# Ternary weight quantisation moved wholly to the vector engine, with one negative-mask buffer, three ternary buffers, and a reordered vector schedule in the dense phase

A Trainium2 kernel in raw Bass, reviewed for correctness before it was run.

## The reference

~~~python
import numpy as np
import jax
import jax.numpy as jnp
def _softmax(x, axis=-1):
    return jax.nn.softmax(x, axis=axis)
def _gelu(x):
    return jax.nn.gelu(x, approximate=True)
def _silu(x):
    return jax.nn.silu(x)
def _sigmoid(x):
    return jax.nn.sigmoid(x)
def _layernorm(x, axis=-1, eps=1e-05):
    m = jnp.mean(x, axis=axis, keepdims=True)
    v = jnp.var(x, axis=axis, keepdims=True)
    return (x - m) / jnp.sqrt(v + eps)
def _scatter_add(tgt, idx, src, axis=0):
    return tgt.at[idx].add(src)
def _segment_sum(src, seg, n):
    return jax.ops.segment_sum(src, seg, n)
kernel_name = 'mk_perceiver_d1_seqx_r2_9a9650'
def setup_inputs(seed: int=0):
    np.random.seed(seed)
    _w = jnp.asarray
    def _rec_inputs():
        import jax
        import jax.numpy as jnp
        _rk = jax.random.key(seed)
        x = -0.0003929 + 0.9999 * jax.random.normal(jax.random.fold_in(_rk, 1), (16, 64, 512), jnp.float32)
        _lenS = 64 - jax.random.randint(jax.random.fold_in(_rk, 7), (16,), 0, max(1, 64 // 4) + 1, jnp.int32)
        _lenS2 = 1601 - jax.random.randint(jax.random.fold_in(_rk, 8), (16,), 0, max(1, 1601 // 4) + 1, jnp.int32)
        _ctx_768P = jax.random.normal(jax.random.fold_in(_rk, 11), (16, 16, 384), jnp.float32)
        _ctx_768c = jax.random.dirichlet(jax.random.fold_in(_rk, 511), 0.3 * jnp.ones((16,), jnp.float32), (16, 1601))
        _ctx_768t = jnp.einsum('bsk,bkd->bsd', _ctx_768c, _ctx_768P)
        _ctx_768t = _ctx_768t * jax.lax.rsqrt(jnp.mean(jnp.square(_ctx_768t)) + 1e-12) * 0.953939
        ctx_768 = -7.36909e-05 + 0.999899 * (_ctx_768t + 0.3 * jax.random.normal(jax.random.fold_in(_rk, 611), (16, 1601, 384), jnp.float32))
        return (x, ctx_768)
    x, ctx_768 = _rec_inputs()
    def _L0_xattn_setup():
        import jax, jax.numpy as jnp
        import numpy as np
        EPS = 1e-05
        def layernorm(x, g, b):
            mu = jnp.mean(x, axis=-1, keepdims=True)
            var = jnp.mean(jnp.square(x - mu), axis=-1, keepdims=True)
            return (x - mu) * jax.lax.rsqrt(var + EPS) * g + b
        key = jax.random.key(seed)
        ks = jax.random.split(key, 12)
        B, L1, L2 = (8, 1024, 1024)
        D1, D2, E = (512, 384, 512)
        s1, s2, se = (D1 ** (-0.5), D2 ** (-0.5), E ** (-0.5))
        return {'modality1': jax.random.normal(ks[0], (B, L1, D1), jnp.float32), 'modality2': jax.random.normal(ks[1], (B, L2, D2), jnp.float32), 'ln1_g': jnp.ones((D1,), jnp.float32), 'ln1_b': jnp.zeros((D1,), jnp.float32), 'ln2_g': jnp.ones((D2,), jnp.float32), 'ln2_b': jnp.zeros((D2,), jnp.float32), 'Wq': jax.random.normal(ks[2], (D1, E), jnp.float32) * s1, 'bq': jax.random.normal(ks[3], (E,), jnp.float32) * 0.01, 'Wk': jax.random.normal(ks[4], (D2, E), jnp.float32) * s2, 'bk': jax.random.normal(ks[5], (E,), jnp.float32) * 0.01, 'Wv': jax.random.normal(ks[6], (D2, E), jnp.float32) * s2, 'bv': jax.random.normal(ks[7], (E,), jnp.float32) * 0.01, 'Wo': jax.random.normal(ks[8], (E, D1), jnp.float32) * se, 'bo': jax.random.normal(ks[9], (D1,), jnp.float32) * 0.01}
    _L0_xattn_all = _L0_xattn_setup()
    _L0_xattn_in = {k: v for k, v in _L0_xattn_all.items() if k in ('ln1_g', 'ln1_b', 'ln2_g', 'ln2_b', 'Wq', 'bq', 'Wk', 'bk', 'Wv', 'bv', 'Wo', 'bo')}
    del _L0_xattn_all
    def _L0_attn_setup():
        import jax, jax.numpy as jnp
        import numpy as np
        import math
        B, L, HID, H = (4, 512, 512, 16)
        DH = HID // H
        MAX_SEQ = 512
        key = jax.random.key(seed)
        ks = jax.random.split(key, 6)
        s = 0.02
        return {'x': jax.random.normal(ks[0], (B, L, HID), jnp.float32), 'Wq': jax.random.normal(ks[1], (HID, HID), jnp.float32) * s, 'bq': jnp.zeros((HID,), jnp.float32), 'Wk': jax.random.normal(ks[2], (HID, HID), jnp.float32) * s, 'bk': jnp.zeros((HID,), jnp.float32), 'Wv': jax.random.normal(ks[3], (HID, HID), jnp.float32) * s, 'bv': jnp.zeros((HID,), jnp.float32), 'Wo': jax.random.normal(ks[4], (HID, HID), jnp.float32) * s, 'bo': jnp.zeros((HID,), jnp.float32), 'rel_emb': jax.random.normal(ks[5], (2 * MAX_SEQ - 1, DH), jnp.float32) * s}
    _L0_attn_all = _L0_attn_setup()
    _L0_attn_in = {k: v for k, v in _L0_attn_all.items() if k in ('Wq', 'bq', 'Wk', 'bk', 'Wv', 'bv', 'Wo', 'bo', 'rel_emb')}
    del _L0_attn_all
    def _L0_ffn_setup():
        import jax, jax.numpy as jnp
        import numpy as np
        EMB = 512
        FF = 4 * EMB
        def _ternary(w):
            scale = jnp.maximum(jnp.mean(jnp.abs(w)), 1e-08)
            w_t = jnp.clip(jnp.round(w / scale), -1.0, 1.0)
            return w + jax.lax.stop_gradient(w_t - w)
        key = jax.random.key(seed)
        kx, k1, k2, kb1, kb2 = jax.random.split(key, 5)
        x = jax.random.normal(kx, (4, 1024, EMB), dtype=jnp.float32)
        lim1 = 1.0 / np.sqrt(EMB)
        lim2 = 1.0 / np.sqrt(FF)
        W1 = jax.random.uniform(k1, (FF, EMB), jnp.float32, -lim1, lim1)
        b1 = jax.random.uniform(kb1, (FF,), jnp.float32, -lim1, lim1)
        W2 = jax.random.uniform(k2, (EMB, FF), jnp.float32, -lim2, lim2)
        b2 = jax.random.uniform(kb2, (EMB,), jnp.float32, -lim2, lim2)
        return {'x': x, 'W1': W1, 'b1': b1, 'W2': W2, 'b2': b2}
    _L0_ffn_all = _L0_ffn_setup()
    _L0_ffn_in = {k: v for k, v in _L0_ffn_all.items() if k in ('W1', 'b1', 'W2', 'b2')}
    del _L0_ffn_all
    return {'x': x, 'ctx_768': ctx_768, 'L0_xattn_ln1_g': _L0_xattn_in['ln1_g'], 'L0_xattn_ln1_b': _L0_xattn_in['ln1_b'], 'L0_xattn_ln2_g': _L0_xattn_in['ln2_g'], 'L0_xattn_ln2_b': _L0_xattn_in['ln2_b'], 'L0_xattn_Wq': _L0_xattn_in['Wq'], 'L0_xattn_bq': _L0_xattn_in['bq'], 'L0_xattn_Wk': _L0_xattn_in['Wk'], 'L0_xattn_bk': _L0_xattn_in['bk'], 'L0_xattn_Wv': _L0_xattn_in['Wv'], 'L0_xattn_bv': _L0_xattn_in['bv'], 'L0_xattn_Wo': _L0_xattn_in['Wo'], 'L0_xattn_bo': _L0_xattn_in['bo'], 'L0_attn_Wq': _L0_attn_in['Wq'], 'L0_attn_bq': _L0_attn_in['bq'], 'L0_attn_Wk': _L0_attn_in['Wk'], 'L0_attn_bk': _L0_attn_in['bk'], 'L0_attn_Wv': _L0_attn_in['Wv'], 'L0_attn_bv': _L0_attn_in['bv'], 'L0_attn_Wo': _L0_attn_in['Wo'], 'L0_attn_bo': _L0_attn_in['bo'], 'L0_attn_rel_emb': _L0_attn_in['rel_emb'], 'L0_ffn_W1': _L0_ffn_in['W1'], 'L0_ffn_b1': _L0_ffn_in['b1'], 'L0_ffn_W2': _L0_ffn_in['W2'], 'L0_ffn_b2': _L0_ffn_in['b2']}
def reference(x, ctx_768, L0_xattn_ln1_g, L0_xattn_ln1_b, L0_xattn_ln2_g, L0_xattn_ln2_b, L0_xattn_Wq, L0_xattn_bq, L0_xattn_Wk, L0_xattn_bk, L0_xattn_Wv, L0_xattn_bv, L0_xattn_Wo, L0_xattn_bo, L0_attn_Wq, L0_attn_bq, L0_attn_Wk, L0_attn_bk, L0_attn_Wv, L0_attn_bv, L0_attn_Wo, L0_attn_bo, L0_attn_rel_emb, L0_ffn_W1, L0_ffn_b1, L0_ffn_W2, L0_ffn_b2):
    import jax
    import jax.numpy as jnp
    def _L0_xattn_ref(modality1, modality2, ln1_g, ln1_b, ln2_g, ln2_b, Wq, bq, Wk, bk, Wv, bv, Wo, bo):
        import jax, jax.numpy as jnp
        import numpy as np
        EPS = 1e-05
        def layernorm(x, g, b):
            mu = jnp.mean(x, axis=-1, keepdims=True)
            var = jnp.mean(jnp.square(x - mu), axis=-1, keepdims=True)
            return (x - mu) * jax.lax.rsqrt(var + EPS) * g + b
        E = Wq.shape[1]
        scaling = E ** (-0.5)
        x1 = layernorm(modality1, ln1_g, ln1_b)
        x2 = layernorm(modality2, ln2_g, ln2_b)
        q = x1 @ Wq + bq
        k = x2 @ Wk + bk
        v = x2 @ Wv + bv
        scores = jnp.einsum('bqe,bke->bqk', q, k) * scaling
        attn = jax.nn.softmax(scores, axis=-1)
        ctx = jnp.einsum('bqk,bke->bqe', attn, v)
        return ctx @ Wo + bo
    def _L0_attn_ref(x, Wq, bq, Wk, bk, Wv, bv, Wo, bo, rel_emb):
        import jax, jax.numpy as jnp
        import numpy as np
        import math
        B, L, HID, H = (4, 512, 512, 16)
        DH = HID // H
        MAX_SEQ = 512
        b, l, hid = x.shape
        dh = rel_emb.shape[1]
        h = hid // dh
        max_seq = (rel_emb.shape[0] + 1) // 2
        def heads(y):
            return y.reshape(b, l, h, dh).transpose(0, 2, 1, 3)
        q = heads(x @ Wq + bq)
        k = heads(x @ Wk + bk)
        v = heads(x @ Wv + bv)
        scores = jnp.einsum('bhid,bhjd->bhij', q, k) / math.sqrt(dh)
        scores = jnp.clip(scores, -100000.0, 100000.0)
        pos_idx = jnp.arange(l)[:, None] - jnp.arange(l)[None, :] + max_seq - 1
        rel_pos = rel_emb[pos_idx]
        scores = scores + jnp.einsum('bhid,ijd->bhij', q, rel_pos)
        attn = jax.nn.softmax(scores, axis=-1)
        attn = attn / (attn.sum(axis=-1, keepdims=True) + 1e-08)
        ctx = jnp.einsum('bhij,bhjd->bhid', attn, v)
        ctx = ctx.transpose(0, 2, 1, 3).reshape(b, l, hid)
        return ctx @ Wo + bo
    def _L0_ffn_ref(x, W1, b1, W2, b2):
        import jax, jax.numpy as jnp
        import numpy as np
        EMB = 512
        FF = 4 * EMB
        def _ternary(w):
            scale = jnp.maximum(jnp.mean(jnp.abs(w)), 1e-08)
            w_t = jnp.clip(jnp.round(w / scale), -1.0, 1.0)
            return w + jax.lax.stop_gradient(w_t - w)
        h = jnp.einsum('bsd,fd->bsf', x, _ternary(W1)) + b1
        h = jax.nn.gelu(h, approximate=False)
        out = jnp.einsum('bsf,df->bsd', h, _ternary(W2)) + b2
        return out
    x = x + _L0_xattn_ref(_layernorm(x, axis=-1), ctx_768, L0_xattn_ln1_g, L0_xattn_ln1_b, L0_xattn_ln2_g, L0_xattn_ln2_b, L0_xattn_Wq, L0_xattn_bq, L0_xattn_Wk, L0_xattn_bk, L0_xattn_Wv, L0_xattn_bv, L0_xattn_Wo, L0_xattn_bo)
    x = x + _L0_attn_ref(_layernorm(x, axis=-1), L0_attn_Wq, L0_attn_bq, L0_attn_Wk, L0_attn_bk, L0_attn_Wv, L0_attn_bv, L0_attn_Wo, L0_attn_bo, L0_attn_rel_emb)
    x = x + _L0_ffn_ref(_layernorm(x, axis=-1), L0_ffn_W1, L0_ffn_b1, L0_ffn_W2, L0_ffn_b2)
    return x
_drawn_inputs = setup_inputs
def setup_inputs(seed=0):
    import zlib
    import numpy as np
    out = dict(_drawn_inputs(seed))
    spreads = {'L0_xattn_ln1_g': (1.0, 0.2),
     'L0_xattn_ln1_b': (0.0, 0.621),
     'L0_xattn_ln2_g': (1.0, 0.2),
     'L0_xattn_ln2_b': (0.0, 0.1),
     'L0_attn_bq': (0.0, 0.8),
     'L0_attn_bk': (0.0, 2.0),
     'L0_attn_bv': (0.0, 0.1),
     'L0_attn_bo': (0.0, 0.1)}
    factors = {'L0_xattn_bq': 37.261,
     'L0_xattn_bk': 64.0,
     'L0_xattn_bv': 7.594,
     'L0_xattn_bo': 7.241,
     'L0_attn_Wq': 8.0,
     'L0_attn_Wk': 8.0,
     'L0_attn_rel_emb': 8.0,
     'L0_ffn_b1': 50.597,
     'L0_ffn_b2': 64.0}
    for name, (base, spread) in spreads.items():
        noise = np.random.default_rng([zlib.crc32(name.encode()), seed]).standard_normal(out[name].shape)
        drawn = base * np.exp(spread * noise) if base else spread * noise
        out[name] = jnp.asarray(drawn.astype(out[name].dtype))
    for name, factor in factors.items():
        out[name] = (out[name] * factor).astype(out[name].dtype)
    return out
~~~

## The kernel before

This version passed the check below.

Parts that the change does not touch are left out, as marked.

~~~python
from contextlib import ExitStack
import concourse.bass as bass
from concourse import mybir
F32 = mybir.dt.float32
F16 = mybir.dt.float16
BF16 = mybir.dt.bfloat16
ALU = mybir.AluOpType
ACT = mybir.ActivationFunctionType
AX = mybir.AxisListType
P = 128
def build_program(nc, A, out, dump=None):
    B, L, D = A["x"].shape
    _, S, DC = A["ctx_768"].shape
    E = A["L0_xattn_Wq"].shape[1]
    ROWS = B * L
    NT = ROWS // P
    KD, KC, KE = D // P, DC // P, E // P
    FT = S // P
    TAIL = S - FT * P
    NJ = FT + 1
    GROUPS = [range(0, 4), range(4, 9), range(9, NJ)]
    NG = len(GROUPS)
    GROUP_OF = {j: g for g, js in enumerate(GROUPS) for j in js}
    BANKT = 512 // L
    SCALE = float(E) ** -0.5
    EPS = 1e-5
    ctx = ExitStack()
    with ctx:
        def sb(name, shape, dt=F32, stack=ctx):
            return stack.enter_context(nc.sbuf_tensor(name, shape, dt))
        def sem(name):
            return ctx.enter_context(nc.semaphore(name))
        bank = [ctx.enter_context(nc.psum_tensor(f"bank{i}", [P, 512], F32)) for i in range(2)]
        scores_ps = [ctx.enter_context(nc.psum_tensor(f"scores_ps{i}", [P, 1024], F32)) for i in range(2)]
        u_ps = ctx.enter_context(nc.psum_tensor("u_ps", [P, 512], F32))
        max_ps = ctx.enter_context(nc.psum_tensor("max_ps", [P, 512], F32))
# ... lines 37 to 42 left out
        VEC = {}
# ... lines 44 to 49 left out
        NVEC = rows
# ... lines 51 to 63 left out
        AREA = 173 * 1024 + 288
# ... lines 65 to 86 left out
        DENSE_KEPT = at
# ... lines 88 to 96 left out
        F = A["L0_ffn_b1"].shape[0]
        KF = F // P
        H = D // A["L0_attn_rel_emb"].shape[1]
        DH = D // H
        HC = P // DH
        HP = H // 2
        REL = 2 * L
        MAXP = (A["L0_attn_rel_emb"].shape[0] + 1) // 2
# ... lines 105 to 111 left out
        DENSE_BIG = at
        WPIECE = 4 * F // 4
# ... lines 114 to 119 left out
        NPART = 3
        a_all, at = carve(at, [P, B, NPART * KC + 1, L], BF16)
        raw = pair([P, NJ, DC])
        y, _ = carve(at - NJ * DC * 4, [P, NT, D])
        xh, xl = [None, None], [None, None]
        for i in range(2):
            xh[i], at = carve(at, [P, NJ, DC], F16)
            xl[i], at = carve(at, [P, NJ, DC], F16)
        xT = pair([P, 2, KC, P], F16)
        st = pair([P, NJ, 6])
        mv = pair([P, NJ, 2])
# ... lines 131 to 134 left out
        pf = pair([P, NJ, L])
        ph = pair([P, NJ, L], F16)
        pl = pair([P, NJ, L], F16)
        mxa, at = carve(at, [P, L])
        mxb, at = carve(at, [P, L])
# ... lines 140 to 148 left out
        assert at <= DENSE_KEPT
        at = DENSE_BIG
        w1T, at = carve(at, [P, KD, F], F16)
        w2T, at = carve(at, [P, KF, D], F16)
        c2T, at = carve(at, [P, KC, P])
        yn, at = carve(at, [P, D])
        yT, at = carve(at, [P, KD, P])
        q2T, at = carve(at, [P, KD, P])
        kbd, at = carve(at, [P, KD, 2, HC, L])
        vbd, at = carve(at, [P, HP, 2, 2, DH])
        anti_f, _ = carve(at, [P, P])
        gs, at = carve(at, [P, H, REL])
        rsk, at = carve(at, [P, H, L])
        early_wraw = [carve(at + i * WPIECE * 4, [P, WPIECE])[0] for i in range(2)]
        ssb, at = carve(at, [P, H, L])
        psb, at = carve(at, [P, H, L])
        ptT, at = carve(at, [P, HP, P])
        ctxT, at = carve(at, [P, KD, P])
        zn, at = carve(at, [P, D])
        zh, at = carve(at, [P, KD, P], F16)
        zl, at = carve(at, [P, KD, P], F16)
        wneg, wter = [None, None], [None, None]
        for i in range(2):
            wneg[i], _ = carve(at + 8192 * i, [P, WPIECE], F16)
            wter[i], _ = carve(at + 8192 * i + 4096, [P, WPIECE], F16)
        gf, at = carve(at, [P, KF, P])
        gh, at = carve(at, [P, KF, P], F16)
        gl, at = carve(at, [P, KF, P], F16)
        xb2, at = carve(at, [P, D])
        ot, at = carve(at, [P, D])
        xc, at = carve(at, [P, D])
        zc, at = carve(at, [P, D])
        wraw = [None, None]
        for i in range(2):
            wraw[i], at = carve(at, [P, WPIECE])
        wraw += early_wraw
        def sm(a, n=1):
            return small[:, a:a + n]
        STAT1, MV1, VE1, RS1, STAT2, MV2, VE2, RS2 = 0, 6, 8, 9, 10, 16, 18, 19
        WSUM, WSCALE, WTHR, WNTHR, BMAX, FS, FINV, BEXP = 20, 28, 30, 32, 39, 40, 41, 42
        ksc = sm(48, KD)
        skew = nc.dram_tensor("skew", (P, H * REL), F32, kind="Internal").ap()
        ws, wr, ww = bank[0], bank[1], max_ps
        gbank = [scores_ps[1][:, 0:512], scores_ps[1][:, 512:1024]]
        names = """consts_ready ident_ready vec_loaded vec_T vec_ready wq_loaded wk_loaded
            ln_stat ln_aggr ln_var ln_rstd ln_done xT_ready yT_out prep_ps prep_out uc_ready a_fp32 a_part
            xvo_loaded wo_ps wo_out sel_ready raw_tail_zero bn_done aggr_done var_ready negmu_ready rstd_ready nb_ready xn_done hi_ready lo_ready
            tp_ready evac_done score_done max_a max_b max_tail max_all maxT_ready maxq_ready maxbc_ready maxbc_copied
            sub_done exp_done ph_ready pl_ready pv_done rz_ready c_ready out_stored
            dense_loaded rows_loaded abv_loaded zeros_done rel_ps rel_step ab_step wsum_done wthr_ready neg_done ter_done turned_w_ps turned_w
            small_done
            c2_ready o_ps o_taken yT_ps yT_taken q2_ps q2_taken k2_ps k2_taken v2_ps v2_taken
# ... lines 201 to 207 left out
        wsum_loaded = [sem(f"wsum_loaded{i}") for i in range(4)]
        wraw_loaded = [sem(f"wraw_loaded{i}") for i in range(4)]
        acur_loaded = [sem(f"acur_loaded{u}") for u in range(2)]
        ctx_in = A["ctx_768"]
        NAF = NPART * (KC + 1)
        tb = [scores_ps[0][:, 0:512], scores_ps[0][:, 512:1024], scores_ps[1][:, 0:512], scores_ps[1][:, 512:1024]]
        xb3 = [bank[0], bank[1], max_ps]
        OUT_WKT = KE
        OUT_WQT = OUT_WKT + KE
        OUT_S = OUT_WQT + KE
        OUT_T = OUT_S + KE
        OUT_QK = OUT_T + KD
        OUT_UC = OUT_QK + 1
        OUT_C = OUT_UC + 1
        XVO_TURNED, XVO_ROW = KE, KE + KC + 1
        WO_OUT = KE
        XVO_EARLY = KE + 2
        EXTRA = {0: ("fold", 0, tb[2], ("a_fp32", KC + 1)),
# ... lines 226 to 231 left out
        FBANK = [wr, ww, wr, ww]
        TURN_AT = [{"k": [0], "relative": [1], "values": [2, 3]},
                   {"scores": [4], "xattn_o": [5], "y_turn": [6], "q": [7], "k": [8], "relative": [9], "att_turn": [10, 11],
                    "values": [12], "att_values": [13], "att_o": [14, 15]}]
        W_BUF = [0, 1, 2, 3, 0, 1, 0, 1]
        W_BEFORE = {4: 0, 5: 1, 6: 4, 7: 5}
        NW = 8
# ... lines 239 to 248 left out
        PV_AT = {j: (2, [j + 5]) for j in range(8)}
        PV_AT |= {9: (1, [0, 1]), 10: (1, [2]), 11: (1, [3]), 12: (1, [4])}
        def back(k, u, d):
            return (k, u) if d == 0 else back(*before(k, u), d - 1)
        def at_least(eng, semaphore, value):
            if not (isinstance(value, int) and value <= 0):
                eng.wait_ge(semaphore, value)
# ... lines 256 to 274 left out
        def _(sp):
# ... lines 276 to 279 left out
            for t in range(NT):
                sp.dma_start(x_sb[:, t, :], A["x"].rearrange("b l d -> (b l) d")[t * P:(t + 1) * P, :]).then_inc(x_loaded[t // (NT // 2)], 16)
            def load_group(n, u, g):
                full = ctx_in[n, 0:FT * P, :] if isinstance(n, int) else ctx_in[bass.ds(n, 1), 0:FT * P, :].squeeze(0)
# ... lines 284 to 293 left out
            sp.dma_start(xwo, A["L0_xattn_Wo"].rearrange("(c p) e -> p c e", p=P)).then_inc(s["xvo_loaded"], 16)
            sp.wait_ge(s["xT_ready"], NT)
            for g in range(NG):
                load_group(1, 1, g)
# ... lines 298 to 302 left out
            load_a(1, 1)
            def load_next(k, u, between=None):
                for g in range(NG):
                    wait_alone(sp, s["lo_ready"], NJ * 2 * k + NJ * u + GROUPS[g][-1] + 1)
# ... lines 307 to 332 left out
            load_next(1, 1)
            sp.wait_ge(s["wsum_done"], NW)
            for dst, key in ((awq, "attn_Wq"), (awk, "attn_Wk"), (awv, "attn_Wv"), (awo, "attn_Wo")):
                sp.dma_start(dst, A["L0_" + key].rearrange("(c p) e -> p c e", p=P)).then_inc(s["dense_loaded"], 16)
# ... lines 337 to 340 left out
            def load_w(i):
                if i in W_BEFORE:
                    sp.wait_ge(s["ter_done"], W_BEFORE[i] + 1)
                src = w_piece(i)
                sp.dma_start(wraw[W_BUF[i]].rearrange("p (c e) -> p c e", c=src.shape[1]), src).then_inc(wraw_loaded[W_BUF[i]], 16)
            for i in range(4):
                load_w(i)
# ... lines 348 to 360 left out
            def store(t):
                wait_alone(sp, s["out_ready"], t + 1)
                sp.dma_start(out_rows[rows(t), :], ot).then_inc(s["stored"], 16)
            def dense(t, c1, c2, c3):
                if c1:
                    skew_store(t)
# ... lines 367 to 372 left out
            run_dense(sp, dense)
            sp.wait_ge(s["stored"], 16 * NT)
        @block.gpsimd
        def _(pool):
# ... lines 377 to 386 left out
            for i in range(4):
                sl = slice(NT // 2 * (i % 2), NT // 2 * (i % 2 + 1))
                pool.wait_ge(s["ln_var"], i + 1)
                pool.tensor_tensor(ln_r[:, sl], ln_ve[:, sl], minus_half[:, 0:NT // 2], ALU.pow).then_inc(s["ln_rstd"], 1)
            def rstd(k, u, g):
                n = 2 * k + u
# ... lines 393 to 403 left out
            def p_low(k, u):
                n = 2 * k + u
                pool.wait_ge(s["ph_ready"], n + 1)
                pool.tensor_tensor(pl[u][:, :, :], pf[u][:, :, :], ph[u][:, :, :], ALU.subtract).then_inc(s["pl_ready"], 1)
            def step(k, u, first=False, last=False):
                for j in range(NJ):
                    low_part(k, u, j)
                    if j == 0:
                        rstd(k, u, 1)
                    if j == 4:
                        rstd(k, u, 2)
                    if j == 8 and not last:
                        rstd(*after(k, u), 0)
                    if j == 10 and not first:
                        p_low(*before(k, u))
            rstd(0, 0, 0)
            step(0, 0, first=True)
            step(0, 1)
            with pool.Fori(1, B // 2 - 1) as k:
                step(k, 0)
                step(k, 1)
            step(B // 2 - 1, 0)
            step(B // 2 - 1, 1, last=True)
            p_low(B // 2 - 1, 1)
            def pw(a, b, t, var, done):
                pool.wait_ge(s[var], t + 1)
                pool.tensor_tensor(sm(b), sm(a), minus_half[:, 0:1], ALU.pow).then_inc(s[done], 1)
            pool.wait_ge(s["c_ready"], B)
            pool.affine_select(out=anti_f[:, :], in_=ones_f[:, :], compare_op=ALU.is_equal, fill=0.0, base=-(P - 1),
                               pattern=[[1, P]], channel_multiplier=1).then_inc(s["rel_step"], 1)
            pool.wait_ge(s["rel_step"], 1)
            pool.wait_ge(s["rows_loaded"], 16 * (HC + 3))
            pool.tensor_tensor(xbo, xbo, xvo_bias, ALU.add).then_inc(s["xb_ready"], 1)
            pool.wait_ge(s["xb_ready"], 1)
            def with_bias(ts):
                for t in ts:
                    pool.tensor_tensor(x_sb[:, t, :], x_sb[:, t, :], xbo, ALU.add).then_inc(s["xb_ready"], 1)
            def negative(i):
                pool.wait_ge(s["wthr_ready"], 2)
                pool.wait_ge(wraw_loaded[W_BUF[i]], 16 * (W_BUF[:i + 1].count(W_BUF[i])))
                at_least(pool, s["ter_done"], i - 1)
                pool.tensor_scalar(wneg[i % 2], wraw[W_BUF[i]], sm(WNTHR + i // 4), None, ALU.is_lt).then_inc(s["neg_done"], 1)
            with_bias([0])
            pool.memset(kbd, 0.0).then_inc(s["zeros_done"], 1)
            pool.memset(vbd, 0.0).then_inc(s["zeros_done"], 1)
            def dense(t, c1, c2, c3):
                if c1:
                    pw(VE1, RS1, t, "va1", "rs1")
                if isinstance(t, int) and t == 0:
                    for i in range(4):
                        negative(i)
                    with_bias(range(1, NT))
                if isinstance(t, int) and t == 1:
                    for i in range(4, NW):
                        negative(i)
                if c2:
                    pw(VE2, RS2, t - 1, "va2", "rs2")
                    pool.wait_ge(s["ao_taken"], t)
                    at_least(pool, s["out_ready"], t - 1)
                    pool.tensor_tensor(xb2, zc, fb2, ALU.add).then_inc(s["xb2_ready"], 1)
            run_dense(pool, dense)
        @block.scalar
        def _(act):
            act.wait_ge(s["ident_ready"], 1)
            act.copy(ident_h[:, :], ident_f[:, :]).then_inc(s["ident_ready"], 1)
            act.copy(ones_h[:, :], ones_f[:, :]).then_inc(s["ident_ready"], 1)
            act.wait_ge(s["vec_ready"], 2)
            for e in range(KE):
                act.wait_ge(s["prep_ps"], e + 1)
                act.copy(wkT[:, e, 0:DC], tb[e][:, 0:DC]).then_inc(s["prep_out"], 1)
            for e in range(KE):
                act.wait_ge(s["prep_ps"], KE + e + 1)
                act.copy(wqT[:, e, :], tb[e]).then_inc(s["prep_out"], 1)
            act.wait_ge(s["prep_ps"], 2 * KE + 2)
            for e in range(KE):
                act.activation(wkT[:, e, DC:DC + 1], u_ps[:, e:e + 1], ACT.Identity, bias=col("xattn_bk", e), scale=1.0).then_inc(s["prep_out"], 1)
            act.wait_ge(s["prep_ps"], 2 * KE + 2)
            for e in range(KE):
                act.activation(t_vec[:, e:e + 1], u_ps[:, KE + e:KE + e + 1], ACT.Identity, bias=col("xattn_bq", e), scale=1.0).then_inc(s["prep_out"], 1)
            for c in range(KD):
                act.wait_ge(s["prep_ps"], 2 * KE + 3 + c)
                act.activation(wqk[:, c, :], tb[c][:, 0:DC + 1], ACT.Identity, bias=0.0, scale=col("xattn_ln1_g", c)).then_inc(s["prep_out"], 1)
            act.wait_ge(s["prep_ps"], 2 * KE + KD + 4)
            act.copy(u_const[:, :], u_ps[:, 8:8 + KC]).then_inc(s["prep_out"], 1)
            act.copy(c_const[:, :], u_ps[:, 16:17]).then_inc(s["prep_out"], 1)
            def rows_out(h):
                for t in range(NT // 2 * h, NT // 2 * (h + 1)):
                    act.wait_ge(s["xT_ready"], t + 1)
                    act.copy(yT_all[:, :, t * P:(t + 1) * P], xb3[t % 3][:, :].rearrange("p (c r) -> p c r", c=KD)).then_inc(s["yT_out"], 1)
            def parts_out(h, part, cs=range(KC + 1)):
                HB = 512 // L
# ... lines 495 to 543 left out
            def magnitudes(i):
                act.wait_ge(wsum_loaded[i % 4], 16 * (i // 4 + 1))
                act.activation(wsum_raw[:, i % 4, :], wsum_raw[:, i % 4, :], ACT.Abs, bias=0.0, scale=1.0,
                               accum_out=sm(WSUM + i)).then_inc(s["wsum_done"], 1)
            def step(k, u, first=False, extra=None):
                for j in range(NJ):
                    norm(k, u, j)
# ... lines 551 to 624 left out
            def turned_out(t, place):
                if not isinstance(t, int) or t > 1:
                    return
                for g in TURN_AT[t].get(place, []):
                    act.wait_ge(s["turned_w_ps"], g + 1)
                    i, half = g // 2, g % 2
                    src = u_ps[:, :].bitcast(F16)
                    if i < NW // 2:
                        act.copy(w1T[:, 2 * half:2 * half + 2, 4 * i * P:4 * (i + 1) * P], src.rearrange("p (o f) -> p o f", o=2)).then_inc(s["turned_w"], 1)
                    else:
                        act.copy(w2T[:, 8 * half:8 * half + 8, (i - 4) * P:(i - 3) * P], src.rearrange("p (f o) -> p f o", f=8)).then_inc(s["turned_w"], 1)
            def dense(t, c1, c2, c3):
                turned_out(t, "scores")
                turned_out(t, "xattn_o")
# ... lines 639 to 661 left out
        def _(pe):
# ... lines 663 to 696 left out
            def turn_rows(h):
                for t in range(NT // 2 * h, NT // 2 * (h + 1)):
                    pe.wait_ge(s["ln_done"], NT + t + 1)
                    at_least(pe, s["yT_out"], t - 2)
                    for c in range(KD):
                        ins = pe.transpose(xb3[t % 3][:, c * P:(c + 1) * P], y[:, t, c * P:(c + 1) * P], ident_f[:, :])
                    ins.then_inc(s["xT_ready"], 1)
            def fold(h, m, dst):
                if m == 0:
                    pe.wait_ge(s["yT_out"], NT // 2 * (h + 1))
                    pe.wait_ge(s["prep_out"], OUT_C)
                for c in range(KD):
# ... lines 709 to 729 left out
            def extra(j):
                kind, i, dst, (readers, count) = EXTRA[j]
                pe.wait_ge(s[readers], count)
                if kind == "fold":
                    fold(1, i, dst)
# ... lines 735 to 739 left out
            turn_rows(1)
            pe.wait_ge(s["yT_out"], NT)
            for i in range(XVO_EARLY):
                at_least(pe, s["wo_out"], WO_OUT + i - 2 if i >= 2 else 0)
# ... lines 744 to 784 left out
            def products(k, u, js):
# ... lines 786 to 789 left out
                for j in js:
# ... lines 791 to 796 left out
                    for b in (ph, pl):
                        ins = pe.matmul(u_ps[:, KC * L:(KC + 1) * L], ones_h[0:m, :], b[u][0:m, j, :], start=False,
                                        stop=(j == NJ - 1 and b is pl), skip_group_check=True)
                    ins.then_inc(s["pv_done"], 1)
            def step(k, u, done=2):
                for j in range(NJ):
# ... lines 803 to 807 left out
                    if done:
                        if j == 1:
                            turn_max(*before(k, u))
                        if j == 2:
                            spread_max(*before(k, u))
                    if j in PV_AT and PV_AT[j][0] <= done:
                        products(*back(k, u, PV_AT[j][0]), PV_AT[j][1])
                    if not done and j in EXTRA:
                        extra(j)
            step(0, 0, done=0)
# ... lines 818 to 828 left out
            pe.wait_ge(s["c_ready"], B)
            pe.wait_ge(s["dense_loaded"], 16 * 4)
            def small_sums():
                pe.wait_ge(s["rel_step"], 1)
                pe.wait_ge(s["rows_loaded"], 16 * (HC + 3))
                pe.matmul(wr[:, 0:REL], rel_rows.rearrange("r h d -> r (h d)"), anti_f[:, :], start=True, stop=True).then_inc(s["rel_ps"], 1)
                pe.wait_ge(s["wsum_done"], NW)
                pe.matmul(ww[:, 0:NW], ones_f[:, :], sm(WSUM, NW), start=True, stop=True).then_inc(s["rel_ps"], 1)
                pe.wait_ge(s["ab_step"], 1)
                pe.transpose(gbank[0][0:1, 0:P], sm(BMAX), ident_f[:, :]).then_inc(s["rel_ps"], 1)
                pe.wait_ge(s["ab_step"], 2)
                pe.matmul(gbank[1][:, 0:2], ones_f[0:1, :], small[0:1, 44:46], start=True, stop=True).then_inc(s["rel_ps"], 1)
            def turn_w(t, place):
                if not isinstance(t, int) or t > 1:
                    return
                for g in TURN_AT[t].get(place, []):
                    i, half = g // 2, g % 2
                    pe.wait_ge(s["ter_done"], i + 1)
                    at_least(pe, s["turned_w"], g)
                    for b in range(8):
                        at = (b % 4) * D + (2 * half + b // 4) * P if i < NW // 2 else (8 * half + b) * P
                        ins = pe.transpose(u_ps[:, b * P // 2:(b + 1) * P // 2].bitcast(F16), wter[i % 2][:, at:at + P], ident_h[:, :])
                    ins.then_inc(s["turned_w_ps"], 1)
            def xattn_o(t):
                pe.wait_ge(s["c2_ready"], t + 1)
                at_least(pe, s["ao_taken"], t - 1)
                for c in range(KC):
                    ins = pe.matmul(ws[:, :], c2T[:, c, :], xwvo[:, c, :], start=(c == 0), stop=(c == KC - 1))
                ins.then_inc(s["o_ps"], 1)
            def att_scores(t):
                pe.wait_ge(s["k2_taken"], KD * HC * (t + 1))
                pe.wait_ge(s["q2_taken"], KD * (t + 1))
                at_least(pe, s["ctx_taken"], 4 * t)
                for c in range(KD):
                    for v in range(2):
                        ins = pe.matmul(scores_ps[0][v * L:(v + 1) * L, c * HC * L:(c + 1) * HC * L], q2T[:, c, v * L:(v + 1) * L],
                                        kbd[:, c, v, :, :].rearrange("p h j -> p (h j)"), start=True, stop=True)
                ins.then_inc(s["s_ps"], 1)
            def ffn_in(t, f4s):
                for f4 in f4s:
                    if f4 == 0:
                        pe.wait_ge(s["zT_taken"], t + 1)
                    if f4 >= 2:
                        pe.wait_ge(s["gelu_done"], KF * t + 4 * (f4 - 1))
                    for f in range(4):
                        for c in range(KD):
                            for z in (zh, zl):
                                ins = pe.matmul(FBANK[f4][:, f * P:(f + 1) * P], w1T[:, c, (4 * f4 + f) * P:(4 * f4 + f + 1) * P], z[:, c, :],
                                                start=(c == 0 and z is zh), stop=(c == KD - 1 and z is zl))
                    ins.then_inc(s["f_ps"], 1)
            def att_turn(t):
# ... lines 880 to 890 left out
            def ffn_out(t, half):
                pe.wait_ge(s["gl_ready%d" % half], t + 1)
                if half == 0:
                    at_least(pe, s["out_ready"], t)
                for f in range(KF // 2 * half, KF // 2 * (half + 1)):
                    for g in (gh, gl):
                        ins = pe.matmul(u_ps[:, :], g[:, f, :], w2T[:, f, :], start=(f == 0 and g is gh), stop=(f == KF - 1 and g is gl))
                if half == 1:
                    ins.then_inc(s["out_ps"], 1)
# ... lines 900 to 932 left out
            def z_turn(t):
# ... lines 934 to 936 left out
                ins.then_inc(s["zT_ps"], 1)
            def dense(t, c1, c2, c3):
                if c2:
                    att_scores(t - 1)
# ... lines 941 to 946 left out
                if c3:
                    z_turn(t - 2)
                    if isinstance(t, int) and t == 2:
                        pe.wait_ge(s["turned_w"], 2 * NW)
                    ffn_in(t - 2, range(3))
                if c1:
# ... lines 953 to 988 left out
        def _(dve):
# ... lines 990 to 1001 left out
            def variances(k, u, g):
                n, js = 2 * k + u, GROUPS[g]
                sl = slice(js[0], js[-1] + 1)
                dve.wait_ge(s["aggr_done"], NJ * n + js[-1] + 1)
                dve.tensor_scalar(nb[u][:, sl], mv[u][:, sl, 0], -1.0, None, ALU.mult).then_inc(s["negmu_ready"], 1)
                dve.tensor_scalar(ve[u][:, sl], mv[u][:, sl, 1], EPS, None, ALU.add).then_inc(s["var_ready"], 1)
            def early_stats():
                dve.wait_ge(s["raw_tail_zero"], 3)
# ... lines 1010 to 1014 left out
            dve.tensor_copy(vec[:, :], max_ps[:, 0:NVEC]).then_inc(s["vec_ready"], 1)
            dve.tensor_scalar(vec_s[:, :], max_ps[:, 0:NVEC], SCALE, None, ALU.mult).then_inc(s["vec_ready"], 1)
            dve.memset(mx[:, L:P], 0.0).then_inc(s["raw_tail_zero"], 1)
            for u in range(2):
                dve.memset(mv[u][:, :, :], 1.0).then_inc(s["raw_tail_zero"], 1)
            def row_stats(i, h):
                src = (x_sb, y)[i]
                half = range(NT // 2 * h, NT // 2 * (h + 1))
                for t in half:
                    if i == 0:
                        dve.wait_ge(x_loaded[h], 16 * (NT // 2))
                    else:
                        dve.wait_ge(s["ln_done"], t + 1)
                    dve.bn_stats(ln_st[:, t, :], src[:, t, :]).then_inc(s["ln_stat"], 1)
                for t in half:
                    dve.wait_ge(s["ln_stat"], NT * i + t + 1)
                    dve.bn_aggr(ln_mv[:, t, :], ln_st[:, t, :]).then_inc(s["ln_aggr"], 1)
                dve.wait_ge(s["ln_aggr"], NT * i + half[-1] + 1)
                dve.tensor_scalar(ln_ve[:, half[0]:half[-1] + 1], ln_mv[:, half[0]:half[-1] + 1, 1], EPS, None, ALU.add).then_inc(s["ln_var"], 1)
            def row_norm(i, h):
                src = (x_sb, y)[i]
# ... lines 1036 to 1056 left out
            def leave(h, part, cs=range(KC + 1)):
                HB = 512 // L
# ... lines 1059 to 1104 left out
            def context(k, u):
                n = 2 * k + u
                dve.wait_ge(s["pv_done"], NJ * (n + 1))
                dve.reciprocal(rz[:, :], u_ps[:, KC * L:(KC + 1) * L]).then_inc(s["rz_ready"], 1)
                dve.wait_ge(s["rz_ready"], n + 1)
                dve.tensor_tensor(cT[:, :, bass.ds(n * L, L)], u_ps[:, 0:KC * L].rearrange("p (c q) -> p c q", q=L),
                                  rz[:, :].unsqueeze(1).to_broadcast([P, KC, L]), ALU.mult).then_inc(s["c_ready"], 1)
            def step(k, u, done=2, last=False):
                for j in range(NJ):
# ... lines 1114 to 1122 left out
                    if done:
                        if j == 1:
                            max_of_query(*before(k, u))
                        if j == 3:
                            copy_max(*before(k, u))
                            subtract_max(*before(k, u))
                    if j == 8 and done == 2:
                        context(*back(k, u, 2))
                    if j == 9:
                        max_first(k, u)
                    if done == 0 and j - 1 in EXTRA and EXTRA[j - 1][0] == "fold":
                        weights(1, *EXTRA[j - 1][1:3])
                    if done == 1 and 1 <= j <= (NPART - 1) * (KC + 1):
                        leave(1, (j - 1) // (KC + 1) + 1, [(j - 1) % (KC + 1)])
            step(0, 0, done=0)
# ... lines 1138 to 1143 left out
            K = B // 2 - 1
# ... lines 1145 to 1155 left out
            def small_values():
                dve.wait_ge(s["rel_ps"], 3)
                dve.tensor_reduce(small[0:1, 44:45], gbank[0][0:1, 0:P], AX.X, ALU.max).then_inc(s["inv_step"], 1)
                dve.tensor_reduce(small[0:1, 45:46], gbank[0][0:1, 0:P], AX.X, ALU.max).then_inc(s["inv_step"], 1)
                dve.wait_ge(s["inv_step"], 2)
                dve.tensor_scalar(ksc[:, :], vec[:, VEC["attn_bk"][0]:VEC["attn_bk"][0] + KD], DH ** -0.5, None, ALU.mult).then_inc(s["ab_step"], 1)
                for w in range(2):
                    link2(dve.tensor_reduce(sm(WSCALE + w), ww[:, NW // 2 * w:NW // 2 * (w + 1)], AX.X, ALU.add))
                link2(dve.tensor_scalar(sm(WTHR, 2), sm(WSCALE, 2), 1.0 / (F * D), 1e-8, ALU.mult, ALU.max))
                dve.tensor_scalar(sm(WNTHR, 2), sm(WTHR, 2), -0.5, None, ALU.mult).then_inc(s["wthr_ready"], 1)
                dve.wait_ge(s["wthr_ready"], 1)
                dve.tensor_scalar(sm(WTHR, 2), sm(WTHR, 2), 0.5, None, ALU.mult).then_inc(s["wthr_ready"], 1)
                dve.wait_ge(s["rel_ps"], 4)
                INT = mybir.dt.int32
                link2(dve.tensor_scalar(sm(BEXP), gbank[1][:, 0:1], float(D), None, ALU.add))
                link2(dve.tensor_scalar(sm(BEXP).bitcast(INT), sm(BEXP).bitcast(INT), 0x7F800000, None, ALU.bitwise_and))
                link2(dve.tensor_scalar(sm(FS).bitcast(INT), sm(BEXP).bitcast(INT), -1.0, float((127 + 14 + 127) << 23), ALU.mult, ALU.add))
                link2(dve.tensor_scalar(sm(FINV).bitcast(INT), sm(BEXP).bitcast(INT), 1.0, float(-(14 << 23)), ALU.mult, ALU.add))
                link2(dve.memset(relbd, 0.0))
                for h in range(HC - 1):
                    link2(dve.tensor_copy(relbd[h * DH:(h + 1) * DH, h, :], wr[h * DH:(h + 1) * DH, 0:REL]))
                dve.tensor_copy(relbd[(HC - 1) * DH:, HC - 1, :], wr[(HC - 1) * DH:, 0:REL]).then_inc(s["small_done"], 1)
            def ternary(i):
                dve.wait_ge(s["neg_done"], i + 1)
                at_least(dve, s["turned_w_ps"], 2 * (i - 1))
                dve.scalar_tensor_tensor(out=wter[i % 2], in0=wraw[W_BUF[i]], scalar=sm(WTHR + i // 4), in1=wneg[i % 2], op0=ALU.is_gt,
                                         op1=ALU.subtract).then_inc(s["ter_done"], 1)
            dve.wait_ge(s["c_ready"], B)
            dve.wait_ge(s["pl_ready"], B)
            dve.tensor_reduce(sm(BMAX), vec[:, VEC["ffn_b1"][0]:VEC["ffn_b1"][0] + KF], AX.X, ALU.max, apply_absolute_value=True).then_inc(s["ab_step"], 1)
            def c2(t):
                at_least(dve, s["o_ps"], t)
                src = cT[:, :, t * P:(t + 1) * P] if isinstance(t, int) else cT[:, :, bass.ds(t * P, P)]
                dve.tensor_copy(c2T, src).then_inc(s["c2_ready"], 1)
            def layer_norm(t, src, dst, stat, mvc, vec_, rsc, names):
                a, b, c_, d_, e_ = names
                dve.bn_stats(sm(stat, 6), src).then_inc(s[a], 1)
                wait_alone(dve, s[a], t + 1)
                dve.bn_aggr(sm(mvc, 2), sm(stat, 6)).then_inc(s[b], 1)
                dve.wait_ge(s[b], t + 1)
                dve.tensor_scalar(sm(vec_), sm(mvc + 1), EPS, None, ALU.add).then_inc(s[c_], 1)
                dve.wait_ge(s[d_], t + 1)
                dve.tensor_scalar(dst, src, sm(mvc), sm(rsc), ALU.subtract, ALU.mult).then_inc(s[e_], 1)
            def softmax_a(t):
                dve.wait_ge(s["s_ps"], t + 1)
                at_least(dve, s["rowexp_done"], t)
                dve.tensor_scalar(ssb.rearrange("p a b -> p (a b)"), scores_ps[0][:, :], 1e5, -1e5, ALU.min, ALU.max).then_inc(s["clip_done"], 1)
                dve.wait_ge(s["clip_done"], t + 1)
# ... lines 1204 to 1209 left out
            def softmax_b(t):
# ... lines 1211 to 1217 left out
                lk(dve.tensor_tensor(rows16[:, 3, :], rows16[:, 1, :], rows16[:, 2, :], ALU.mult), 2)
                lk(dve.tensor_scalar(rows16[:, 3, :], rows16[:, 3, :], 1e-8, None, ALU.add), 3)
                lk(dve.reciprocal(rows16[:, 4, :], rows16[:, 3, :]), 4)
                lk(dve.tensor_tensor(rows16[:, 4, :], rows16[:, 4, :], rows16[:, 2, :], ALU.mult), 5)
# ... lines 1222 to 1229 left out
            def x2(t):
                dve.wait_ge(s["x1_step"], t + 1)
                dve.wait_ge(s["ao_ps"], t + 1)
                at_least(dve, s["xb2_ready"], t)
                dve.tensor_tensor(zc, tile(t), ws[:, :], ALU.add).then_inc(s["ao_taken"], 1)
                dve.wait_ge(s["ao_taken"], t + 1)
                layer_norm(t, zc, zn, STAT2, MV2, VE2, RS2, ("st2", "ag2", "va2", "rs2", "z_ready"))
            def gelu_parts(t, half):
                sl = slice(KF // 2 * half, KF // 2 * (half + 1))
                dve.wait_ge(s["gelu_done"], KF * t + KF // 2 * (half + 1))
                if half == 0:
                    at_least(dve, s["out_ps"], t)
                dve.tensor_scalar(gh[:, sl, :], gf[:, sl, :], sm(FS), None, ALU.mult).then_inc(s["gh_ready"], 1)
                dve.wait_ge(s["gh_ready"], 2 * t + half + 1)
                dve.scalar_tensor_tensor(out=gl[:, sl, :], in0=gf[:, sl, :], scalar=sm(FS), in1=gh[:, sl, :], op0=ALU.mult,
                                         op1=ALU.subtract).then_inc(s["gl_ready%d" % half], 1)
            def ctx_out(t):
# ... lines 1247 to 1256 left out
                for v in range(2):
                    for b2 in range(2):
                        r = slice(b2 * L, (b2 + 1) * L)
                        dve.tensor_tensor(vbd[v * L:(v + 1) * L, :, b2, v, :], src[r, :, v, :], bias[r, :, v, :],
                                          ALU.add).then_inc(s["v2_taken"], 1)
            def z_low(t):
                dve.wait_ge(s["zh_taken"], t + 1)
                dve.tensor_tensor(zl.rearrange("p a b -> p (a b)"), ww[:, :], zh.rearrange("p a b -> p (a b)"), ALU.subtract).then_inc(s["zT_taken"], 1)
            def result(t):
                dve.wait_ge(s["out_ps"], t + 1)
                dve.wait_ge(s["xb2_ready"], t + 1)
                at_least(dve, s["stored"], 16 * t)
                dve.scalar_tensor_tensor(out=ot, in0=u_ps[:, :], scalar=sm(FINV), in1=xb2, op0=ALU.mult, op1=ALU.add).then_inc(s["out_ready"], 1)
            def dense(t, c1, c2_, c3):
                first = t if isinstance(t, int) and t < 2 else None
                if c3:
                    z_low(t - 2)
                if c1:
                    x1(t)
                if first == 0:
                    small_values()
                if c2_:
                    softmax_a(t - 1)
                if first is not None:
                    ternary(4 * first)
                if c3:
                    gelu_parts(t - 2, 0)
                    gelu_parts(t - 2, 1)
                if c2_:
                    softmax_b(t - 1)
                if first is not None:
                    ternary(4 * first + 1)
                    ternary(4 * first + 2)
                if c2_:
                    ctx_out(t - 1)
                if first == 0:
                    dve.wait_ge(s["zeros_done"], 2)
                    dve.wait_ge(s["abv_loaded"], 16)
                    ternary(3)
                if c1:
                    v_out(t)
                if c3:
                    result(t - 2)
                if first == 1:
                    ternary(7)
                if c1 and not (isinstance(t, int) and t == NT - 1):
                    c2(t + 1)
                if c2_:
                    x2(t - 1)
            c2(0)
            run_dense(dve, dense)
def kernel(**inputs):
    import numpy as _np
    import concourse.bacc as _bacc
    from concourse import mybir as _mybir
    from concourse.bass_utils import run_bass_kernel_spmd as _run
    nc = _bacc.Bacc("TRN2", target_bir_lowering=False, num_devices=1)
    arrays, args = {}, {}
    for name, a in inputs.items():
        a = _np.ascontiguousarray(a)
        arrays[f"in_{name}_dram"] = a
        args[name] = nc.dram_tensor(f"in_{name}_dram", a.shape, _mybir.dt.from_np(a.dtype), kind="ExternalInput").ap()
    out = nc.dram_tensor("out_dram", inputs["x"].shape, _mybir.dt.float32, kind="ExternalOutput").ap()
    build_program(nc, args, out)
    return _run(nc, [arrays], core_ids=[0]).results[0]["out_dram"]
~~~

## The change

The change takes the "less than minus threshold" comparison of each FFN weight piece off GpSimd and runs it on the vector engine, directly before the comparison that completes the ternary piece. Because both steps are then in one in-order queue, one mask buffer suffices, and the freed space becomes a third ternary buffer so that the vector engine can run further ahead of the PE transposes. The copy of the next cross-attention tile is issued right after `x1`, and `v_out(0)` is placed ahead of two ternary pieces, so that the PE receives its inputs sooner. In its `dense` trips, GpSimd is left with the reciprocal square roots and the bias additions.

~~~diff
--- before.py
+++ after.py
@@ -166,12 +166,10 @@
         ctxT, at = carve(at, [P, KD, P])
         zn, at = carve(at, [P, D])
         zh, at = carve(at, [P, KD, P], F16)
         zl, at = carve(at, [P, KD, P], F16)
-        wneg, wter = [None, None], [None, None]
-        for i in range(2):
-            wneg[i], _ = carve(at + 8192 * i, [P, WPIECE], F16)
-            wter[i], _ = carve(at + 8192 * i + 4096, [P, WPIECE], F16)
+        wneg, _ = carve(at, [P, WPIECE], F16)
+        wter = [carve(at + (i + 1) * WPIECE * 2, [P, WPIECE], F16)[0] for i in range(3)]
         gf, at = carve(at, [P, KF, P])
         gh, at = carve(at, [P, KF, P], F16)
         gl, at = carve(at, [P, KF, P], F16)
         xb2, at = carve(at, [P, D])
@@ -437,26 +435,16 @@
             pool.wait_ge(s["xb_ready"], 1)
             def with_bias(ts):
                 for t in ts:
                     pool.tensor_tensor(x_sb[:, t, :], x_sb[:, t, :], xbo, ALU.add).then_inc(s["xb_ready"], 1)
-            def negative(i):
-                pool.wait_ge(s["wthr_ready"], 2)
-                pool.wait_ge(wraw_loaded[W_BUF[i]], 16 * (W_BUF[:i + 1].count(W_BUF[i])))
-                at_least(pool, s["ter_done"], i - 1)
-                pool.tensor_scalar(wneg[i % 2], wraw[W_BUF[i]], sm(WNTHR + i // 4), None, ALU.is_lt).then_inc(s["neg_done"], 1)
             with_bias([0])
             pool.memset(kbd, 0.0).then_inc(s["zeros_done"], 1)
             pool.memset(vbd, 0.0).then_inc(s["zeros_done"], 1)
             def dense(t, c1, c2, c3):
                 if c1:
                     pw(VE1, RS1, t, "va1", "rs1")
                 if isinstance(t, int) and t == 0:
-                    for i in range(4):
-                        negative(i)
                     with_bias(range(1, NT))
-                if isinstance(t, int) and t == 1:
-                    for i in range(4, NW):
-                        negative(i)
                 if c2:
                     pw(VE2, RS2, t - 1, "va2", "rs2")
                     pool.wait_ge(s["ao_taken"], t)
                     at_least(pool, s["out_ready"], t - 1)
@@ -846,9 +834,9 @@
                     pe.wait_ge(s["ter_done"], i + 1)
                     at_least(pe, s["turned_w"], g)
                     for b in range(8):
                         at = (b % 4) * D + (2 * half + b // 4) * P if i < NW // 2 else (8 * half + b) * P
-                        ins = pe.transpose(u_ps[:, b * P // 2:(b + 1) * P // 2].bitcast(F16), wter[i % 2][:, at:at + P], ident_h[:, :])
+                        ins = pe.transpose(u_ps[:, b * P // 2:(b + 1) * P // 2].bitcast(F16), wter[i % 3][:, at:at + P], ident_h[:, :])
                     ins.then_inc(s["turned_w_ps"], 1)
             def xattn_o(t):
                 pe.wait_ge(s["c2_ready"], t + 1)
                 at_least(pe, s["ao_taken"], t - 1)
@@ -1175,11 +1163,15 @@
                 for h in range(HC - 1):
                     link2(dve.tensor_copy(relbd[h * DH:(h + 1) * DH, h, :], wr[h * DH:(h + 1) * DH, 0:REL]))
                 dve.tensor_copy(relbd[(HC - 1) * DH:, HC - 1, :], wr[(HC - 1) * DH:, 0:REL]).then_inc(s["small_done"], 1)
             def ternary(i):
+                dve.wait_ge(s["wthr_ready"], 2)
+                dve.wait_ge(wraw_loaded[W_BUF[i]], 16 * (W_BUF[:i + 1].count(W_BUF[i])))
+                at_least(dve, s["ter_done"], i)
+                dve.tensor_scalar(wneg, wraw[W_BUF[i]], sm(WNTHR + i // 4), None, ALU.is_lt).then_inc(s["neg_done"], 1)
                 dve.wait_ge(s["neg_done"], i + 1)
-                at_least(dve, s["turned_w_ps"], 2 * (i - 1))
-                dve.scalar_tensor_tensor(out=wter[i % 2], in0=wraw[W_BUF[i]], scalar=sm(WTHR + i // 4), in1=wneg[i % 2], op0=ALU.is_gt,
+                at_least(dve, s["turned_w_ps"], 2 * (i - 2))
+                dve.scalar_tensor_tensor(out=wter[i % 3], in0=wraw[W_BUF[i]], scalar=sm(WTHR + i // 4), in1=wneg, op0=ALU.is_gt,
                                          op1=ALU.subtract).then_inc(s["ter_done"], 1)
             dve.wait_ge(s["c_ready"], B)
             dve.wait_ge(s["pl_ready"], B)
             dve.tensor_reduce(sm(BMAX), vec[:, VEC["ffn_b1"][0]:VEC["ffn_b1"][0] + KF], AX.X, ALU.max, apply_absolute_value=True).then_inc(s["ab_step"], 1)
@@ -1274,8 +1266,10 @@
                 if c1:
                     x1(t)
                 if first == 0:
                     small_values()
+                if c1 and not (isinstance(t, int) and t == NT - 1):
+                    c2(t + 1)
                 if c2_:
                     softmax_a(t - 1)
                 if first is not None:
                     ternary(4 * first)
@@ -1285,23 +1279,24 @@
                 if c2_:
                     softmax_b(t - 1)
                 if first is not None:
                     ternary(4 * first + 1)
-                    ternary(4 * first + 2)
+                if first == 1:
+                    ternary(6)
                 if c2_:
                     ctx_out(t - 1)
                 if first == 0:
                     dve.wait_ge(s["zeros_done"], 2)
                     dve.wait_ge(s["abv_loaded"], 16)
-                    ternary(3)
                 if c1:
                     v_out(t)
+                if first == 0:
+                    ternary(2)
+                    ternary(3)
                 if c3:
                     result(t - 2)
                 if first == 1:
                     ternary(7)
-                if c1 and not (isinstance(t, int) and t == NT - 1):
-                    c2(t + 1)
                 if c2_:
                     x2(t - 1)
             c2(0)
             run_dense(dve, dense)
~~~

## The check

The check is the build for the chip, then a run in the instruction-level simulator with its race detector on. The run must end, and the outputs must be finite and agree with the reference within bounds. The ways it can end:

A. it passes
B. a data race: two accesses to the same memory (SBUF, PSUM or DRAM) that nothing orders, a PSUM bank conflict among them
C. a semaphore race: a wait that different increments can meet, or an increment or clear that is not ordered with a wait and can change what the wait sees
D. deadlock or hang: instructions wait on each other for ever, whether the build finds the cycle, the simulator stops, or the run times out
E. NaN or inf turns up in an output or on the way
F. wrong values: finite, but they differ from the reference by more than the check allows
G. a read of memory that was never written or still holds another tile's data, or an access out of bounds
H. the build refuses the kernel: no space, an operand or instruction that the hardware rules do not allow, or a check of the builder such as low-precision accumulation
I. the chip stops the program with an error

## The review, before the run

**Space and aliasing.** `WPIECE` is 2048, so each F16 buffer takes 4096 bytes. `wneg` plus three `wter` take 16384 bytes, the same span as before. That span is shared with `gf` (8192), `gh` (4096) and `gl` (4096). These are first written at t = 2, behind `pe.wait_ge(s["turned_w"], 2 * NW)`, then `f_ps`, then `gelu_done`. By then every transpose has been read out. Safe.

**First writes over the early phase.** The vector engine now writes parts that GpSimd wrote before. It has waited for `c_ready` B and `pl_ready` B, and `small_values` adds `rel_ps`. That covers the PE, ScalarE and GpSimd users of the old area.

**`wneg`, single buffer.** Piece i writes after `at_least(dve, s["ter_done"], i)`, so the previous reader has finished. It is read after `neg_done` i+1. Both semaphores have one producer.

**`wter`, three buffers.** Piece i replaces piece i−3, whose two transposes are g = 2(i−3) and 2(i−3)+1, so the required count is 2(i−2). The code waits for exactly that: 2, 4, 6, 8, 10 for pieces 3 to 7. PE reads `wter[i % 3]`, which matches.

**`wraw`.** The vector engine now waits on `wraw_loaded` itself: 16 for pieces 0–3, 32 for pieces 4 and 5, 48 for pieces 6 and 7. Reloads wait for `ter_done` 1, 2, 5 and 6, which now follow both reads. No second load can meet an earlier wait.

**Early `wraw` aliases.** `wraw[2]` lies on `ssb`/`psb`; `wraw[3]` lies on `ptT`/`ctxT`/`zn`. Pieces 2 and 3 move behind `v_out(0)` but stay in dense(0). `ssb` is first written in `softmax_a(0)` of dense(1). `ternary(3)` waits for piece 2 and `ternary(4)` waits for piece 3. PE also waits for `ter_done` 4 at "y_turn", before "att_turn". Safe.

**Deadlock.** In dense(0), PE turns only pieces 0 and 1, and both are made before `v_out(0)`. "scores" of dense(1) needs piece 2, which needs `v_out(0)`, which needs only PE work from dense(0). "k" needs piece 4, after `softmax_a(0)` as before. Pieces 5 to 7 keep their places relative to `softmax_b`, `ctx_out` and `x2`, and their transpose waits are one piece looser. GpSimd loses waits and gains none.

**Earlier `c2(t + 1)`.** It waits for `o_ps` ≥ t+1, which `x1(t)` must already have met in order to read `ws`. So `c2T` is free and there is no cycle. The total of `c2_ready` is unchanged.

**Least trusted place.** `c2_ready` used to imply that `v_out(t)` was done; now it does not. For t ≥ 2, `xattn_o(t)` also waits for `ao_taken` ≥ t−1, which sits in `x2(t-2)` at the end of the vector engine's dense(t−1). For t = 1 that wait vanishes, because `at_least(..., 0)` emits nothing. `ws` itself is safe, since `x1(0)` reads it before `c2(1)`. If the unseen values product also used `ws`, `v_out(0)` would matter. But the "scores" turn, listed ahead of "xattn_o", waits for `ter_done` 3, and piece 2 now follows `v_out(0)`. PE's later work waits for `x1(1)`.

**GpSimd `with_bias`.** The bias additions for tiles 1–7 now run earlier. Their old readers ended before `c_ready`. `x1(1)` could not have relied on the removed comparisons, so its wait must be on `xb_ready`; that line is not shown.

**Numerics and rules.** The comparisons, thresholds and dtypes are the same. GpSimd and the vector engine both take this `tensor_scalar` form. All operands start at partition 0. `zeros_done` and `abv_loaded` are still awaited before `v_out(0)`.

Chances: A 87%, B 5%, C 1%, D 3%, E 0.5%, F 1.5%, G 1%, H 1%, I 0%.

Forecast: A

## The result

The version passed the check.

## An earlier try

An earlier version of this change failed with a data race:

~~~text
RaceCondition: Single-core race (core 0)
WRITE(area) without proper synchronization with prior op READ(area) which is DVE instruction #973, but this WRITE is only synchronized with DVE instructions through #972.
Prior Instruction I-7679 : DVE TensorScalarPtr wait:S[neg_done]>=1 out=[dt.float16@area_set+69776:[[88720, 128], [1, 2048]]] in=[dt.float32@area_set+40008:[[44360, 128], [1, 2048]], dt.float32@area_set+12966:[[44360, 128], [1, 1]], dt.float16@area_set+67728:[[88720, 128], [1, 2048]]] op0=AluOpType.is_gt reverse0=False op1=AluOpType.subtract reverse1=False apply_transpose=False is_tensor_scalar_addr=False is_scalar_tensor_tensor=True is_tensor_tensor_scan=False negate_second_output=False  update:S[ter_done]++1
Current Instruction I-7682 : DVE TensorScalarPtr wait:S[wraw_loaded1]>=16 out=[dt.float16@area_set+67728:[[88720, 128], [1, 2048]]] in=[dt.float32@area_set+42056:[[44360, 128], [1, 2048]], dt.float32@area_set+12968:[[44360, 128], [1, 1]]] op0=AluOpType.is_lt reverse0=False op1=AluOpType.bypass reverse1=False apply_transpose=False is_tensor_scalar_addr=False is_scalar_tensor_tensor=False is_tensor_tensor_scan=False negate_second_output=False  update:S[neg_done]++1
~~~

From that version to this one:

~~~diff
--- before.py
+++ after.py
@@ -1160,18 +1160,19 @@
                 link2(dve.tensor_scalar(sm(FS).bitcast(INT), sm(BEXP).bitcast(INT), -1.0, float((127 + 14 + 127) << 23), ALU.mult, ALU.add))
                 link2(dve.tensor_scalar(sm(FINV).bitcast(INT), sm(BEXP).bitcast(INT), 1.0, float(-(14 << 23)), ALU.mult, ALU.add))
                 link2(dve.memset(relbd, 0.0))
                 for h in range(HC - 1):
                     link2(dve.tensor_copy(relbd[h * DH:(h + 1) * DH, h, :], wr[h * DH:(h + 1) * DH, 0:REL]))
                 dve.tensor_copy(relbd[(HC - 1) * DH:, HC - 1, :], wr[(HC - 1) * DH:, 0:REL]).then_inc(s["small_done"], 1)
             def ternary(i):
                 dve.wait_ge(s["wthr_ready"], 2)
                 dve.wait_ge(wraw_loaded[W_BUF[i]], 16 * (W_BUF[:i + 1].count(W_BUF[i])))
+                at_least(dve, s["ter_done"], i)
                 dve.tensor_scalar(wneg, wraw[W_BUF[i]], sm(WNTHR + i // 4), None, ALU.is_lt).then_inc(s["neg_done"], 1)
                 dve.wait_ge(s["neg_done"], i + 1)
                 at_least(dve, s["turned_w_ps"], 2 * (i - 2))
                 dve.scalar_tensor_tensor(out=wter[i % 3], in0=wraw[W_BUF[i]], scalar=sm(WTHR + i // 4), in1=wneg, op0=ALU.is_gt,
                                          op1=ALU.subtract).then_inc(s["ter_done"], 1)
             dve.wait_ge(s["c_ready"], B)
             dve.wait_ge(s["pl_ready"], B)
             dve.tensor_reduce(sm(BMAX), vec[:, VEC["ffn_b1"][0]:VEC["ffn_b1"][0] + KF], AX.X, ALU.max, apply_absolute_value=True).then_inc(s["ab_step"], 1)
             def c2(t):
~~~

## Which parts matter

Each of these was run through the same check:

- the change without its part at lines 170 to 173 (from `wneg, wter = [None, None], [None, None]`) of the kernel before: was refused by the build ("IndexError: list index out of range /   line 977, in _: run_dense(pe, dense) /   line 266, in run_dense: step(1, True, True, False)")
- the change without its part at lines 441 to 458 (from `def negative(i):`) of the kernel before: was refused by the build ("AssertionError: tensor_scalar partition size mismatch: AP[0] has 2048 partitions, AP[1] has 128 partitions /   line 462, in _: run_dense(pool, dense) /   line 263, in run_dense: step(0, True, False, False)")
- the change without its part at lines 1179 to 1278 (from `dve.wait_ge(s["neg_done"], i + 1)`) of the kernel before: was refused by the build ("AssertionError: scalar_tensor_tensor partition size mismatch: AP[0] has 128 partitions, AP[2] has 2048 partitions /   line 1296, in _: run_dense(dve, dense) /   line 263, in run_dense: step(0, True, False, False)")

## Why

**The mask buffer decides the case.** `ternary(i)` writes `wneg` with the `is_lt` instruction and reads it with the `scalar_tensor_tensor`. The next piece writes the same 4096 bytes. What orders that write behind the earlier read is `at_least(dve, s["ter_done"], i)`: piece i starts its mask only when i ternary pieces are complete.

The earlier try lacked this line and failed. Its prior instruction waits for `neg_done` ≥ 1 and reads the mask at offset 67728, so it is piece 0. Its current instruction waits for `wraw_loaded1` ≥ 16 and writes offset 67728, so it is piece 1.

The detector counted that write as synchronised only through DVE instruction #972, while the read was #973. Both run on the vector engine, one after the other, and the detector did not take that program order as proof. Adding the one wait is the only difference to the version that passes.

**The other direction.** The read of the mask follows its write through `dve.wait_ge(s["neg_done"], i + 1)`, and it needs this wait although both are on one engine. The Trainium skill's page "VectorE: DVE Perf Modes" states that the pipeline drain does not make a same-engine read-after-write safe.

**Three ternary buffers.** Piece i overwrites piece i−3, whose transposes are groups 2(i−3) and 2(i−3)+1. The wait `at_least(dve, s["turned_w_ps"], 2 * (i - 2))` asks for exactly those, and PE reads `wter[i % 3]`. A count of `2 * (i - 3)` would release the buffer one piece too early (not run). The old `2 * (i - 1)` would have been safe for the data but one piece stricter.

**Raw pieces.** Reloads wait for `W_BEFORE[i] + 1`, that is `ter_done` 1, 2, 5 and 6. The `ter_done` instruction itself waits for `neg_done`, so each count covers both reads of the raw piece. The comparison's own wait asks for 16, 32 or 48 on its buffer's semaphore, which matches `W_BUF`.

**Aliases.** The four buffers fill 16384 bytes, the same as `gf`, `gh` and `gl` together. The PE's `ffn_in`, which feeds them, comes after `pe.wait_ge(s["turned_w"], 2 * NW)`; the lines that write `gf` are left out. `wraw[2]` shares bytes with `ssb` and `psb`. Pieces 2 and 3 moved later, but they stay in the trip t = 0, and `ternary(3)` waits for piece 2 before `softmax_a(0)` comes in the trip t = 1.

**Order between engines.** In the trip t = 0, `TURN_AT` gives PE groups 0 to 3, which are pieces 0 and 1. On the vector engine both stand before `v_out(0)`. PE's group 4 falls in the trip t = 1 and needs piece 2, which now follows `v_out(0)`. `ternary(3)` needs two turned groups, and PE turns those from piece 0 in the trip t = 0.

The earlier `c2(t + 1)` waits for `o_ps` ≥ t + 1. `xattn_o(t)` raises that count; it needs `c2(t)` and, for t ≥ 2, an `ao_taken` count that was set in the trip before.

**What stays open.** The three runs with a part left out all stopped in the build, on an index or a partition size, because old and new indexing of `wneg` and `wter` do not fit together. They show that the parts must change together and say nothing about ordering. The new placement of `c2`, `v_out` and the pieces was never run apart from the rest. The bodies of `x1` and `v_out` and most of PE's dense trip are left out, so there the pass itself is the evidence.

## On a chip

The pass does not show whether the write over a mask still being read, which the detector refused in the earlier try, would spoil data on a chip; nothing shown settles this. It also leaves the gain in time open. The SBUF page says that a vector instruction in a 2-port mode and a GpSimd instruction lock each other out of the shared port pair, so the real overlap has to be measured.

## The review in hindsight

The forecast was right. The step that decided it was "Piece i writes after `at_least(dve, s["ter_done"], i)`, so the previous reader has finished." The earlier try shows that this is the line on which the result turns. The counts for `wter` and `wraw` were worked out with numbers, and they and the `ssb` alias agree with the code.

One argument is short: "`ws` itself is safe, since `x1(0)` reads it before `c2(1)`". It leaves out the semaphore: `xattn_o(1)` writes `ws` on the PE after its wait for `c2_ready`, which `c2(1)` raises behind `x1(0)` on the vector engine. This is not the case that the detector refused for `wneg`, where the later write had no wait that covered the read. The lines of `x1` are left out, and the pass shows that the detector found no race there.

## What to carry to other kernels

When two steps move from two engines onto one and their buffers shrink to one, keep a wait for the reuse: the detector here did not accept program order on the vector engine as proof that an earlier read had finished. Ask for each buffer which wait covers the write before the read and which covers the read before the next write. When the number of buffers changes, recompute the distance in the reuse wait together with every modulus on the writing and the reading engine.
